# A change to a kernel

A Trainium2 kernel in raw Bass. Each change is traced through the code before it is run; then its result is given, and at the end why.

## The inputs

From the reference program:

~~~python
kernel_name = 'mk_pixart_resid_d4_seqx_r8_5deb8b'
~~~

The reference program's inputs, by name, type and shape:

~~~text
x: float32 [4, 512, 128]
ctx_1024: float32 [4, 77, 128]
condB_tau: float32 [4]
fside_BxS2_0: float32 [4, 77]
condB_pt: float32 [4]
_lenS2: int32 [4]
L0_xcond_Wq: float32 [128, 128]
L0_xcond_bq: float32 [128]
L0_xcond_Wk: float32 [128, 128]
L0_xcond_bk: float32 [128]
L0_xcond_Wv: float32 [128, 128]
L0_xcond_bv: float32 [128]
L0_xcond_Wo: float32 [128, 128]
L0_xcond_bo: float32 [128]
L0_ffn_router_w: float32 [128, 16]
L0_ffn_router_b: float32 [16]
L0_ffn_w1: float32 [16, 128, 256]
L0_ffn_b1: float32 [16, 256]
L0_ffn_w2: float32 [16, 256, 128]
L0_ffn_b2: float32 [16, 128]
L1_xcond_Wq: float32 [128, 128]
L1_xcond_bq: float32 [128]
L1_xcond_Wk: float32 [128, 128]
L1_xcond_bk: float32 [128]
L1_xcond_Wv: float32 [128, 128]
L1_xcond_bv: float32 [128]
L1_xcond_Wo: float32 [128, 128]
L1_xcond_bo: float32 [128]
L1_ffn_Wr: float32 [128, 8]
L1_ffn_br: float32 [8]
L1_ffn_W1: float32 [8, 128, 256]
L1_ffn_b1: float32 [8, 256]
L1_ffn_W2: float32 [8, 256, 128]
L1_ffn_b2: float32 [8, 128]
L2_xcond_W_a: float32 [128, 128]
L2_xcond_W_c: float32 [128, 256]
L2_ffn_in_proj_w: float32 [384, 128]
L2_ffn_in_proj_b: float32 [384]
L2_ffn_out_w: float32 [128, 128]
L2_ffn_out_b: float32 [128]
L2_ffn_ln1_g: float32 [128]
L2_ffn_ln1_b: float32 [128]
L2_ffn_router_w: float32 [8, 128]
L2_ffn_router_b: float32 [8]
L2_ffn_w1: float32 [8, 128, 128]
L2_ffn_b1: float32 [8, 128]
L2_ffn_w2: float32 [8, 128, 128]
L2_ffn_b2: float32 [8, 128]
L2_ffn_ln2_g: float32 [128]
L2_ffn_ln2_b: float32 [128]
L3_xcond_Wq: float32 [128, 128]
L3_xcond_bq: float32 [128]
L3_xcond_Wk: float32 [128, 128]
L3_xcond_bk: float32 [128]
L3_xcond_Wv: float32 [128, 128]
L3_xcond_bv: float32 [128]
L3_xcond_Wo: float32 [128, 128]
L3_xcond_bo: float32 [128]
L3_ffn_gate_w: float32 [16, 128]
L3_ffn_gate_bias: float32 [16]
L3_ffn_w1: float32 [16, 64, 128]
L3_ffn_w2: float32 [16, 128, 64]
L3_ffn_w3: float32 [16, 64, 128]
L3_ffn_ws1: float32 [64, 128]
L3_ffn_ws2: float32 [128, 64]
L3_ffn_ws3: float32 [64, 128]
~~~

## The kernel

This version passes the check below. Parts that the changes do not touch are left out, as marked.

~~~python
from contextlib import ExitStack
import numpy as np
import concourse.bass as bass
from concourse import mybir
from concourse.alu_op_type import AluOpType as ALU
F32 = mybir.dt.float32
BF16 = mybir.dt.bfloat16
U32 = mybir.dt.uint32
I32 = mybir.dt.int32
ACT = mybir.ActivationFunctionType
AX = mybir.AxisListType
P = 128
NB = 4
SQ = 512
TPB = SQ // P
NT = NB * TPB
SK = 77
CK = NB * SK
NH = 16
DK = P // NH
NG = 4
HPG = NH // NG
PAIRS = NH // 2
# ... lines 24 to 29 stand in the diff
NL = len(LAYERS)
ATTN_NO = {0: 0, 2: 1, 6: 2}
EXPERTS = {1: 16, 3: 8, 5: 8, 7: 16}
HIDDEN_CHUNKS = {1: 2, 3: 2, 5: 1}
GLU_PAIRS = 9
ROWS = {}
# ... lines 36 to 43 left out
for _name, _n in (("ident", 128), ("head_mask", HPG), ("low_rows", 1), ("high_rows", 1), ("pick_head", NH),
                  ("iota16", 16), ("iota77", SK), ("iota_col", 1)):
# ... lines 46 to 54 left out
SMALL = ("small0", "small1")
# ... lines 56 to 59 left out
class Slots:
    def __init__(self, made, read):
        self.made, self.read = made, read
        self.uses = dict.fromkeys(BANK, 0)
        self.turn = {}
        self.where = {}
    def take(self, job, kind):
        turn = self.turn.get(kind, 0)
        self.turn[kind] = turn + 1
        slot = kind[turn % len(kind)]
# ... lines 70 to 83 left out
def build(nc, A, out):
    with ExitStack() as ctx:
        def sb(name, shape, dt=F32):
            return ctx.enter_context(nc.sbuf_tensor("s_" + name, shape, dt))
        def sem(name):
            return ctx.enter_context(nc.semaphore(name))
        PS = ctx.enter_context(nc.psum_tensor("psum_all", [P, 8, 512], F32))
        X = sb("x_resid", [P, NT, P])
        XN = sb("x_normed", [P, NT, P])
        XT = sb("x_turned", [P, NB, SQ])
# ... lines 94 to 113 left out
        QKV = arena[:, 0:6144].rearrange("p (t s c) -> p t s c", t=NB, s=TPB)
        H5 = sb("h5", [P, NT, P])
        PV5 = w1[3][:, :, :].rearrange("p e c -> p (e c)")
        LCTX = w2[3][:, :, :, :].rearrange("p e c d -> p (e c d)").rearrange("p (t j d) -> p t j d", t=NB, j=TPB)
        stats = sb("stats", [P, TPB, 6])
# ... lines 119 to 129 left out
        keep = spare[:, 0:CK].rearrange("p (b s) -> p b s", b=NB)
        negm = spare[:, CK:2 * CK].rearrange("p (b s) -> p b s", b=NB)
        Eloc = spare[:, 2 * CK:3 * CK]
        Gc = spare[0:SK, 3 * CK:3 * CK + NB * P].rearrange("p (b d) -> p b d", b=NB)
        m5 = spare[:, 1536:2560].rearrange("p (a b c) -> p a b c", a=2, b=2)
        V2 = sb("v2", [SK, NB, NH, 32])
        tscale = sb("tscale", [P, NB])
        QS = 3
# ... lines 138 to 150 left out
        PROD = (arena[:, 6144:8192], hT[:, 0:2, :, :].rearrange("p a b c -> p (a b c)"))
        drow = hT[0:1, 0, :, :].rearrange("p a b -> p (a b)")[:, 0:3 * CK].rearrange("p (j s) -> p j s", j=3)
        dparts = hT[0:1, 1, 0, 0:3 * CK // 2].bitcast(BF16).rearrange("p (j s) -> p j s", j=3)
        LPT = T1[:, 0:2, :, :].rearrange("p a b c -> p (a b c)").bitcast(F32).rearrange("p (b c) -> p b c", b=NB)
        LS = (T2[:, 0:2, :, :].rearrange("p a b c -> p (a b c)").bitcast(F32)[:, 0:NB * TPB * SK]
# ... lines 156 to 166 left out
        r1 = sb("r1", [P, 4, TPB])
# ... lines 168 to 173 left out
        ident = consts[:, 0:128]
# ... lines 175 to 191 left out
        s_w = {k: sem(f"weights_loaded_{k}") for k in ("a", "m1", "m3", "m5", "m7", "loc")}
# ... lines 193 to 216 left out
        s_lg = sem("gauss_arg_ready")
        s_ge = sem("gauss_ready")
        s_gc = sem("gauss_context_ready")
        s_ls = sem("local_scores_ready")
        s_lx = sem("local_exps_ready")
        s_lp = sem("local_probs_ready")
# ... lines 223 to 228 stand in the diff
        s_actc = sem("act_chain")
        s_dve = [sem(f"dve_chain{i}") for i in range(NL + 1)]
        s_pv = sem("values_summed")
        s_yglu = sem("glu_summed")
        units = [(L, b) for L in range(NL) for b in range(NB)]
# ... lines 234 to 243 left out
            if b < NB - 1:
                return (L, b + 1)
            return (L + 1, 0) if L + 1 < NL and LAYERS[L + 1] not in (LOCAL, MHA) else None
        def ahead(u, n):
            L, b = u
# ... lines 249 to 257 stand in the diff
            L, b = u
            todo = []
            v = following(u)
            if v:
                todo += [(stage, *v) for stage in (("M0", "M1", "M2", "M3", "MT") if LAYERS[v[0]] == ATTN
                                                   else ("front", "R", "CT"))]
            v = ahead(u, 2)
            if v:
                todo += [(stage, *v) for stage in ("front", "Q")]
            v = ahead(u, 3)
            if v:
# ... lines 269 to 274 stand in the diff
            if LAYERS[L] == GLU:
                at = {"R": 2 if engine == "pe" else 3, "CT": 6 if engine == "pe" else 7}
                todo = [(at.get(x[1], x[0]), *x[1:]) for x in todo]
            return todo
        BEFORE = ([(stage, 0, 0) for stage in ("keys", "stats", "norm", "front", "Q", "values")]
                  + [(stage, 0, 1) for stage in ("stats", "norm", "front")]
                  + [(stage, 0, 0) for stage in ("M0", "M1", "M2", "M3", "MT")]
                  + [("Q", 0, 1), ("stats", 0, 2), ("norm", 0, 2)])
        norms = [("in", L, b) for stage, L, b in BEFORE if stage == "stats"]
        for L, b in units:
# ... lines 285 to 290 left out
            norms += [("in", *v) for _, stage, *v in plan((L, b), "dve")
                      if stage == "stats" or stage == "front" and LAYERS[v[0]] != MHA and LAYERS[v[0]] != ATTN]
# ... lines 293 to 310 left out
        def _(pe):
            def start(job, kind):
                slots.take(job, kind)
                w = slots.before(job)
                if w:
                    pe.wait_ge(*w)
                return slots.bank(job)
            def finish(job, ins):
                ins.then_inc(slots.is_made(job)[0], 1)
            def have(job):
                pe.wait_ge(*slots.is_read(job))
            def turn(job, src, ready, value):
                pe.wait_ge(ready, value)
                k = start(job, SMALL)
                for i in range(TPB):
                    mm = pe.transpose(PS[:, k, 128 * i:128 * i + 128], src[:, i, :], ident)
                finish(job, mm)
            def front(L, b):
                turn(("T", L, b), XN[:, TPB * b:TPB * b + TPB, :], s_xn, n_in[L, b])
# ... lines 330 to 336 left out
            def values(a):
                k = start(("V", a), SMALL)
                for b in range(NB):
                    mm = pe.matmul(PS[0:SK, k, 128 * b:128 * b + 128], ctxT[:, SK * b:SK * b + SK],
# ... lines 341 to 363 left out
            def turn_max(L, b):
# ... lines 365 to 367 left out
                for i in range(TPB):
                    mm = pe.transpose(PS[0:2 * NH, k, 128 * i:128 * i + 128], nmx2[:, u % 2, i, :], ident)
                finish(("MT", L, b), mm)
            def attn_unit(L, b, hook):
                u = n_attn[L, b]
                def scores(p):
                    k = start(("S", L, b, p), WIDE)
                    for y in range(2):
                        h = 2 * p + y
                        keys = slice(SK * b, SK * b + SK)
                        pe.matmul(PS[0:SK, k + y, :], KS1[:, h, keys], T1[:, u % QS, h // HPG, :],
                                  start=True, stop=False)
                        mm = pe.matmul(PS[0:SK, k + y, :], KS2[:, h, keys], T2[:, u % QS, h // HPG, :],
                                       start=False, stop=True)
                    finish(("S", L, b, p), mm)
# ... lines 383 to 389 left out
                for p in range(PAIRS):
                    if p % 2:
# ... lines 392 to 396 left out
                        for j in range(HPG):
                            mm = pe.matmul(PS[32 * j:32 * j + 32, k, :], V2[:, b, HPG * g + j, :],
# ... lines 399 to 402 left out
                        else:
                            mm.then_inc(s_pv, 1)
# ... lines 405 to 408 left out
            def attn_out(L, b):
                pe.wait_ge(s_prod, n_attn[L, b] + 1)
                k = start(("O", L, b), SMALL)
                for i in range(TPB):
                    mm = pe.matmul(PS[:, k, 128 * i:128 * i + 128], att[:, 5, 128 * i:128 * i + 128],
                                   wattn[:, ATTN_NO[L], 3, :], start=True, stop=True)
                finish(("O", L, b), mm)
            def route(L, b):
# ... lines 417 to 420 left out
                for i in range(TPB):
                    mm = pe.matmul(PS[:, k, 16 * i:16 * i + EXPERTS[L]], XT[:, b, 128 * i:128 * i + 128], rw[L],
                                   start=True, stop=True)
                finish(("R", L, b), mm)
            def turn_combine(L, b):
# ... lines 426 to 428 left out
                for i in range(TPB):
                    if LAYERS[L] == GLU:
                        mm = pe.transpose(PS[0:64, k, 128 * i:128 * i + 128], c7[:, b % 2, i, :], ident)
                    else:
                        mm = pe.transpose(PS[0:EXPERTS[L], k, 128 * i:128 * i + 128],
                                          C[:, TPB * b + i, 0:EXPERTS[L]], ident)
                finish(("CT", L, b), mm)
            def moe_unit(L, b, hook):
                E, NC = EXPERTS[L], HIDDEN_CHUNKS[L]
                pe.wait_ge(s_w[f"m{L}"], 16 * 3)
                def hidden(e):
                    k = start(("H", L, b, e), WIDE)
                    for c in range(NC):
                        mm = pe.matmul(PS[:, k + c, :], w1[L][:, e, 128 * c:128 * c + 128], XT[:, b, :],
# ... lines 443 to 445 left out
                have(("CT", L, b))
                k = start(("B2", L, b), ACC)
                for i in range(TPB):
                    mm = pe.matmul(PS[:, k, 128 * i:128 * i + 128], cT[0:E, b % 2, 128 * i:128 * i + 128],
                                   b2[L][:, :], start=True, stop=True)
                finish(("B2", L, b), mm)
                for e in range(E):
                    if e + 1 < E:
                        hidden(e + 1)
                    k = start(("Y", L, b, e), ACC)
                    have(("H", L, b, e))
                    hs = (E * b + e) % HS
                    for i in range(TPB):
                        for c in range(NC):
                            mm = pe.matmul(PS[:, k, 128 * i:128 * i + 128],
                                           hT[:, hs, c, 128 * i:128 * i + 128],
                                           w2[L][:, e, c, :], start=(c == 0), stop=(c == NC - 1))
                    finish(("Y", L, b, e), mm)
                    hook(e)
            def glu_unit(L, b, hook):
                pe.wait_ge(s_w["m7"], 16 * 3)
                pe.wait_ge(s_pick, 2)
                def hidden(p):
                    k = start(("H", L, b, p), WIDE)
                    pe.matmul(PS[:, k, :], w1[7][:, p, :], XT[:, b, :], start=True, stop=True)
                    finish(("H", L, b, p),
                           pe.matmul(PS[:, k + 1, :], w3_7[:, p, :], XT[:, b, :], start=True, stop=True))
                    have(("CT", L, b))
                    k = start(("CB", L, b, p), SMALL)
                    finish(("CB", L, b, p), pe.matmul(PS[:, k, :], pick7[:, 128 * p:128 * p + 128],
# ... lines 476 to 478 left out
                for p in range(GLU_PAIRS):
# ... lines 480 to 483 left out
                    have(("CB", L, b, p))
                    for i in range(TPB):
                        mm = pe.matmul(PS[:, k, 128 * i:128 * i + 128], gl[:, (GLU_PAIRS * b + p) % 3, 1, 128 * i:128 * i + 128],
                                       w2[7][:, p, :], start=(p == 0 and i == 0), stop=(p == GLU_PAIRS - 1),
                                       skip_group_check=True)
                    if p == GLU_PAIRS - 1:
                        finish(("Y", L, b), mm)
# ... lines 491 to 516 stand in the diff
                    k = start(("LC", b), SMALL)
                    finish(("LC", b), pe.matmul(PS[:, k, :], Gc[:, b, :], LPT[0:SK, b, :],
                                                start=True, stop=True))
                for b in range(NB):
                    have(("LC", b))
                    k = start(("LO", b), SMALL)
                    for i in range(TPB):
                        o = PS[:, k, 128 * i:128 * i + 128]
                        pe.matmul(o, hT[:, b % HS, b // HS, 128 * i:128 * i + 128], wloc[:, 1, :],
                                  start=True, stop=False)
                        mm = pe.matmul(o, XT[:, b, 128 * i:128 * i + 128], wloc[:, 2, :], start=False, stop=True)
                    finish(("LO", b), mm)
            def mha_layer(L):
                for b in range(NB):
                    front(L, b)
                pe.wait_ge(s_w["m5"], 16 * 3)
                for b in range(NB):
                    have(("T", L, b))
                for i in range(TPB):
                    for b in range(NB):
                        k = start(("QKV", b, i), SMALL)
                        finish(("QKV", b, i), pe.matmul(PS[:, k, 0:3 * P], XT[:, b, 128 * i:128 * i + 128],
                                                        win5[:, 0:3 * P], start=True, stop=True))
                pe.wait_ge(s_c5, TPB)
                for b in range(NB):
                    k = start(("AT", b), SMALL)
                    for i in range(TPB):
                        mm = pe.transpose(PS[:, k, 128 * i:128 * i + 128], LCTX[:, b, i, :], ident)
                    finish(("AT", b), mm)
                    have(("AT", b))
                    k = start(("AO", b), SMALL)
                    for i in range(TPB):
                        mm = pe.matmul(PS[:, k, 128 * i:128 * i + 128],
                                       hT[:, b % HS, b // HS, 128 * i:128 * i + 128],
                                       win5[:, 3 * P:4 * P], start=True, stop=True)
                    finish(("AO", b), mm)
# ... lines 553 to 556 left out
            def mha_front(L, b):
                turn(("T2", L, b), H5[:, TPB * b:TPB * b + TPB, :], s_h5, b + 1)
            def stage_of(stage, L, b):
                if stage in ("stats", "norm"):
                    pass
                elif stage == "keys":
                    pe.wait_ge(s_c, 16 * 2)
# ... lines 564 to 569 stand in the diff
                    project_q(L, b)
                elif stage == "MT":
                    turn_max(L, b)
                elif stage == "R":
                    route(L, b)
                elif stage == "CT":
# ... lines 576 to 580 left out
            for n, (L, b) in enumerate(units):
                if LAYERS[L] == LOCAL:
                    if b == 0:
                        local_layer(L)
# ... lines 585 to 587 left out
                todo = plan((L, b), "pe")
                prev = units[n - 1] if n and LAYERS[units[n - 1][0]] == ATTN else None
                def hook(step, early=False):
                    for at, stage, *v in todo:
                        if at != step:
                            continue
                        if LAYERS[L] == ATTN and stage[0] == "M" and stage != "MT":
                            max_scores(*v, int(stage[1]), range(NG // 2) if early else range(NG // 2, NG))
                        elif not early:
                            stage_of(stage, *v)
                    if early:
                        return
                    if step == OUT_AT and prev:
# ... lines 601 to 607 stand in the diff
        def _(dve):
            count = [0] * (NL + 1)
            stage = [0]
            routing = []
            def link(ins):
                j = stage[0]
                count[j] += 1
                ins.then_inc(s_dve[j], 1)
                dve.wait_ge(s_dve[j], count[j])
            def made(job):
                dve.wait_ge(*slots.is_made(job))
                return slots.bank(job)
            def read(job, ins):
                ins.then_inc(slots.is_read(job)[0], 1)
            def settled(job):
                dve.wait_ge(*slots.is_read(job))
            def norm_stats(which, L, b, src):
# ... lines 625 to 627 left out
                for i in range(TPB):
                    ins = dve.bn_stats(stats[:, i, :], src[:, i, :])
                link(ins)
                for i in range(TPB):
                    ins = dve.bn_aggr(mv[:, n % 2, i, :], stats[:, i, :])
                ins.then_inc(s_stat, 1)
            def norm_apply(which, L, b, src, dst):
# ... lines 635 to 637 left out
                for i in range(TPB):
                    ins = dve.tensor_scalar(dst[:, i, :], src[:, i, :], mv[:, n % 2, i, 0:1], rstd[:, n % 2, i:i + 1],
                                            ALU.subtract, ALU.mult)
# ... lines 641 to 646 left out
            def front_stats(L, b):
                if L == 0:
                    dve.wait_ge(s_x[b], 16)
                norm_stats("in", L, b, tiles(X, b))
            def front_apply(L, b):
                norm_apply("in", L, b, tiles(X, b), tiles(XN, b))
            def front(L, b):
                front_stats(L, b)
                front_apply(L, b)
            def delta_parts():
# ... lines 657 to 660 left out
                dve.tensor_tensor(dparts[:, 2, :], drow[:, 2, :], dparts[:, 1, :], ALU.subtract).then_inc(s_delta, 1)
# ... lines 662 to 677 left out
            def values(a):
# ... lines 679 to 682 left out
                for half in range(2):
                    for sub in range(2):
                        hs = slice(8 * half + 4 * sub, 8 * half + 4 * sub + 4)
                        c0 = 16 * half + 8 * sub
                        for b in range(NB):
                            ins = dve.tensor_tensor(V2[:, b, hs, c0:c0 + DK], v[:, b, hs, :], bias[:, hs, :], ALU.add)
# ... lines 689 to 694 left out
            def split_q(L, b):
# ... lines 696 to 702 left out
                read(("Q", L, b), dve.tensor_scalar(qf[:, :], PS[:, k, :], col(f"bq{ATTN_NO[L]}"), tscale[:, b:b + 1],
                                                    ALU.add, ALU.mult))
# ... lines 705 to 712 left out
                dve.tensor_tensor(q[:, 2, :], qr[:, :], q[:, 1, :], ALU.subtract).then_inc(s_q3, 1)
# ... lines 714 to 723 left out
            def max_parts(L, b):
# ... lines 725 to 730 left out
                dve.tensor_tensor(nmx2[:, u % 2, :, NH:2 * NH], m, nmxh[:, :, :], ALU.subtract).then_inc(s_nmx, 1)
# ... lines 732 to 739 left out
            def divide_heads(L, b):
# ... lines 741 to 744 left out
                dve.tensor_tensor(att[:, 5, :], att[:, 3, :], att[:, 2, :], ALU.mult).then_inc(s_prod, 1)
# ... lines 746 to 751 left out
            def spread(ap, n):
                return ap.unsqueeze(len(ap.shape)).to_broadcast(list(ap.shape) + [n])
            def over(ap, n):
                return ap.unsqueeze(1).to_broadcast([ap.shape[0], n] + list(ap.shape[1:]))
# ... lines 756 to 763 left out
            def chosen(dst, K, n):
                io = const("iota16")[:, 0:n]
                for i in range(TPB):
                    ins = dve.tensor_tensor(oh[:, i, 0:K, 0:n], over(io, K), spread(if8[:, i, 0:K], n), ALU.is_equal)
# ... lines 768 to 771 left out
            def logits_of(L, b):
                k = made(("R", L, b))
                E = EXPERTS[L]
                z = PS[:, k, 0:16 * TPB].rearrange("p (i e) -> p i e", i=TPB)[:, :, 0:E]
                read(("R", L, b), dve.tensor_tensor(lg[:, :, 0:E], z, over(row(f"rb{L}"), TPB), ALU.add))
                settled(("R", L, b))
                return lg[:, :, 0:E]
            def route_moe(L, b):
                E = EXPERTS[L]
# ... lines 781 to 787 left out
                dve.tensor_tensor(w, z, spread(v8[:, :, 0], E), ALU.subtract).then_inc(s_lr, 1)
# ... lines 789 to 798 left out
                dve.tensor_tensor(tiles(C, b)[:, :, 0:E], em, spread(r1[:, 1, :], E), ALU.mult).then_inc(s_cw, 1)
                dve.wait_ge(s_cw, n + 1)
            def route_mha(L, b):
                E = EXPERTS[L]
# ... lines 803 to 810 left out
            def route_glu(L, b):
                n = n_moe[L, b]
                dve.wait_ge(s_cw, n)
                dve.wait_ge(*slots.is_read(("R", L, b)))
# ... lines 815 to 823 left out
                sm = r16[:, 3, :, :]
                for i in range(TPB):
                    ins = dve.tensor_tensor(sm[:, i, :].rearrange("p (g e) -> p g e", g=4),
                                            s[:, i, :].rearrange("p (g e) -> p g e", g=4), spread(kg[:, i, :], 4), ALU.mult)
                link(ins)
                for i in range(TPB):
                    v = sm[:, i, :].rearrange("p (g e) -> p g e", g=4)
                    ins = dve.tensor_tensor(v, v, spread(kb[:, i, :], 4), ALU.add)
# ... lines 832 to 845 left out
                dve.tensor_tensor(d[:, :, 32:48], lg[:, :, :], c7h[:, 1, :, :], ALU.subtract).then_inc(s_cw, 1)
                dve.wait_ge(s_cw, n + 1)
            def moe_unit(L, b, hook):
                dst = H5 if L == 5 else X
                E = EXPERTS[L]
# ... lines 851 to 854 left out
                for e in range(E):
                    k = made(("Y", L, b, e))
                    settled(last)
                    for i in range(TPB):
                        t = TPB * b + i
                        ins = dve.scalar_tensor_tensor(dst[:, t, :], PS[:, k, 128 * i:128 * i + 128],
                                                       C[:, t, e:e + 1], dst[:, t, :], ALU.mult, ALU.add)
                    last = ("Y", L, b, e)
                    read(last, ins)
                    hook(e)
                settled(last)
                if L == 5:
# ... lines 867 to 869 left out
                    g, s = over(row("ln2_g"), TPB), over(row("ln2_b"), TPB)
                    link(dve.tensor_tensor(y, y, g, ALU.mult))
                    link(dve.tensor_tensor(y, y, s, ALU.add))
                    link(dve.tensor_tensor(tiles(X, b), tiles(X, b), y, ALU.add))
            def glu_unit(L, b, hook):
                for p in range(GLU_PAIRS):
# ... lines 876 to 878 left out
                    k = made(("H", L, b, p))
                    read(("H", L, b, p), dve.tensor_tensor(gl[:, x, 0, :], PS[:, k + 1, :], gl[:, x, 0, :], ALU.mult))
                    settled(("H", L, b, p))
                    k = made(("CB", L, b, p))
                    if n >= 3:
                        glu_summed(dve, n - 3)
                    read(("CB", L, b, p), dve.tensor_tensor(gl[:, x, 1, :], PS[:, k, :], gl[:, x, 0, :], ALU.mult))
                    hook(p)
                k = made(("Y", L, b))
                x = tiles(X, b)
                read(("Y", L, b), dve.tensor_tensor(x, PS[:, k, :].rearrange("p (i d) -> p i d", i=TPB), x, ALU.add))
            def window_prep():
# ... lines 891 to 895 left out
                link(dve.tensor_scalar(st, pt, WINDOW, 0.0, ALU.subtract, ALU.max))
                link(dve.tensor_scalar(lrow[:, 3, :], pt, WINDOW, None, ALU.add))
                link(dve.tensor_tensor(en, lrow[:, 3, :], lf, ALU.min))
                io = const("iota77")
                for b in range(NB):
                    ins = dve.tensor_scalar(negm[:, b, :], io, st[:, b:b + 1], None, ALU.is_ge)
                link(ins)
                for b in range(NB):
                    ins = dve.scalar_tensor_tensor(keep[:, b, :], io, en[:, b:b + 1], negm[:, b, :], ALU.is_le, ALU.mult)
                link(ins)
# ... lines 906 to 932 stand in the diff
                    link(dve.tensor_tensor(x, tiles(XN, b), x, ALU.add))
                    front_stats(L + 1, b)
                    if b:
# ... lines 936 to 977 stand in the diff
                    link(dve.tensor_tensor(h, h, over(row("ln1_g"), TPB), ALU.mult))
                    dve.tensor_tensor(h, h, over(row("ln1_b"), TPB), ALU.add).then_inc(s_h5, 1)
                    dve.wait_ge(s_h5, b + 1)
                for b in range(NB):
                    k = made(("AO", b))
                    dve.wait_ge(s_ob, b + 1)
                    h = tiles(H5, b)
                    read(("AO", b), dve.tensor_tensor(h, PS[:, k, :].rearrange("p (i d) -> p i d", i=TPB), tiles(XN, b), ALU.add))
                    settled(("AO", b))
# ... lines 987 to 989 left out
                for _ in route_mha(L, 0):
                    pass
                finish_h(NB - 1)
            def stage_of(stage, L, b):
                if stage == "stats":
                    front_stats(L, b)
                elif stage == "norm":
                    front_apply(L, b)
# ... lines 998 to 1003 stand in the diff
                elif stage == "values":
                    values(0)
                elif stage == "Q":
                    split_q(L, b)
                elif stage == "MT":
                    max_parts(L, b)
                elif stage == "R":
                    routing[:] = [{MOE: route_moe, MHA: route_mha, GLU: route_glu}[LAYERS[L]](L, b)]
                    next(routing[0], None)
                elif stage != "CT":
# ... lines 1014 to 1023 left out
            for n, (L, b) in enumerate(units):
                stage[0] = L
                if LAYERS[L] == LOCAL:
                    if b == 0:
                        local_layer(L)
# ... lines 1029 to 1031 left out
                todo = plan((L, b), "dve")
# ... lines 1033 to 1035 left out
                def hook(step):
                    if step == ADD_AT + (LAYERS[L] == GLU) and prev:
                        add_out(*prev)
                    if routing:
                        next(routing[0], None)
                    for at, *x in todo:
                        if at == step:
                            stage_of(*x)
                    if step == DIVIDE_AT and prev:
# ... lines 1045 to 1053 stand in the diff
                        hook(p)
                else:
                    {MOE: moe_unit, MHA: moe_unit, GLU: glu_unit}[LAYERS[L]](L, b, hook)
        @block.scalar
        def _(act):
            chain = [0]
            def made(job):
                act.wait_ge(*slots.is_made(job))
                return slots.bank(job)
            def read(job, ins):
                ins.then_inc(slots.is_read(job)[0], 1)
            def move(job, dst, src):
                k = made(job)
                read(job, nc.scalar.copy(dst, src(k)))
            def front(L, b):
                move(("T", L, b), XT[:, b, :], lambda k: PS[:, k, :])
            def place_max(L, b):
                u = n_attn[L, b]
                move(("MT", L, b), T2[96:128, u % QS, :, :],
                     lambda k: PS[0:2 * NH, k, :].unsqueeze(1).to_broadcast([2 * NH, NG, SQ]))
            def attn_unit(L, b, hook):
                u = n_attn[L, b]
                for p in range(PAIRS):
                    k = made(("S", L, b, p))
                    if PAIRS * u + p >= ES:
                        values_summed(act, PAIRS * u + p - ES)
                    read(("S", L, b, p), nc.scalar.activation(Eexp[:, (PAIRS * u + p) % ES, :, :], PS[0:SK, k:k + 2, :], ACT.Exp))
                    hook(p)
            def part_heads(L, b):
                u = n_attn[L, b]
                k = made(("PV", L, b, 0))
# ... lines 1085 to 1087 left out
                read(("PV", L, b, 0), nc.scalar.mul(att[:, 1, :], PS[:, k, :], const("low_rows")))
            def route(L, b):
                E = EXPERTS[L]
                if LAYERS[L] == GLU:
                    act.wait_ge(s_cw, n_moe[L, b])
                    k = made(("R", L, b))
                    read(("R", L, b), nc.scalar.activation(r16[:, 0, :, :], PS[:, k, 0:16 * TPB].rearrange("p (i e) -> p i e", i=TPB),
                                                           ACT.Sigmoid))
                elif LAYERS[L] == MOE:
                    act.wait_ge(s_lr, n_exp[L, b] + 1)
                    nc.scalar.activation(r16[:, 2, :, 0:E], r16[:, 0, :, 0:E], ACT.Exp).then_inc(s_le, 1)
            def turn_combine(L, b):
                if LAYERS[L] == GLU:
                    move(("CT", L, b), cT7[:, b % 2, :], lambda k: PS[0:64, k, :])
                else:
                    move(("CT", L, b), cT[0:EXPERTS[L], b % 2, :], lambda k: PS[0:EXPERTS[L], k, :])
            def moe_unit(L, b, hook):
                E, NC = EXPERTS[L], HIDDEN_CHUNKS[L]
                for e in range(E):
                    k = made(("H", L, b, e))
                    n = E * b + e
                    if n >= HS:
                        act.wait_ge(*slots.is_made(("Y", L, (n - HS) // E, (n - HS) % E)))
# ... lines 1111 to 1113 left out
                    read(("H", L, b, e), ins)
                    hook(e)
            def glu_unit(L, b, hook):
                for p in range(GLU_PAIRS):
                    n = GLU_PAIRS * b + p
                    k = made(("H", L, b, p))
                    if n >= 3:
                        m = n - 3
# ... lines 1122 to 1137 stand in the diff
                    k = made(("LO", b))
                    read(("LO", b), nc.scalar.activation(XN[:, TPB * b:TPB * b + TPB, :],
                                                         PS[:, k, :].rearrange("p (i d) -> p i d", i=TPB), ACT.Tanh))
            def mha_layer(L):
                for b in range(NB):
                    front(L, b)
                for j in range(TPB):
                    act.wait_ge(s_s5, j + 1)
                    sc = m5[:, j % 2, 0, :]
                    nc.scalar.activation(sc, sc, ACT.Exp, scale=ATT_SCALE).then_inc(s_e5, 1)
                for b in range(NB):
                    move(("AT", b), hT[:, b % HS, b // HS, :], lambda k: PS[:, k, :])
                    if b == NB - 2:
                        move(("T2", L, 0), XT[:, 0, :], lambda k: PS[:, k, :])
                turn_combine(L, 0)
# ... lines 1153 to 1158 stand in the diff
                    route(L, b)
                elif stage == "CT":
                    turn_combine(L, b)
            act.wait_ge(s_c, 16 * 2)
            nc.scalar.copy(KS2[96:128, :, :], const("pick_head")[96:128, :].unsqueeze(2).to_broadcast([32, NH, CK])).then_inc(s_pick, 1)
            for x in BEFORE:
                stage_of(*x)
                if x == ("Q", 0, 0):
# ... lines 1167 to 1173 left out
            for n, (L, b) in enumerate(units):
                if b == 0 and L:
                    if LAYERS[L - 1] == ATTN:
                        values_summed(act, PAIRS * n_attn[L - 1, NB - 1] + PAIRS - 1)
                    elif LAYERS[L - 1] in (MOE, MHA):
                        act.wait_ge(*slots.is_made(("Y", L - 1, NB - 1, EXPERTS[L - 1] - 1)))
                if LAYERS[L] == LOCAL:
                    if b == 0:
                        local_layer(L)
# ... lines 1183 to 1185 left out
                todo = plan((L, b), "act")
                prev = units[n - 1] if n and LAYERS[units[n - 1][0]] == ATTN else None
                def hook(step):
                    for at, *x in todo:
                        if at == step:
                            stage_of(*x)
                    if step == 5 and LAYERS[L] == ATTN:
# ... lines 1193 to 1195 left out
        def _(pool):
# ... lines 1197 to 1199 left out
            for half in range(2):
                for sub in range(2):
                    h0, c0 = 8 * half + 4 * sub, 16 - 16 * half + 8 * sub
                    for b in range(NB):
                        ins = pool.memset(V2[:, b, h0:h0 + 4, c0:c0 + DK], 1.0)
            ins.then_inc(s_pool0, 1)
# ... lines 1206 to 1211 stand in the diff
                        pool.wait_ge(s_pin, j + 1)
                        if j >= 2:
                            pool.wait_ge(s_s5, j - 1)
                        prod = PROD[j % 2].rearrange("p (t s c) -> p t s c", t=NB, s=NB)
                        for t in range(NB):
                            ins = pool.tensor_tensor(prod[:, t, :, :],
                                                     QKV[:, t, j, 0:P].unsqueeze(1).to_broadcast([P, NB, P]),
                                                     QKV[:, :, j, P:2 * P], ALU.mult)
                        ins.then_inc(s_p5, 1)
                        if j == 1:
                            for t in range(NB):
# ... lines 1223 to 1228 stand in the diff
                pool.tensor_tensor(rstd[:, n % 2, :], vare[:, n % 2, :], mhalf[:, :], ALU.pow).then_inc(s_rstd, 1)
                if which == "in" and LAYERS[L] == ATTN:
                    pool.wait_ge(s_xn, n_in[L, b])
                    x = X[:, TPB * b:TPB * b + TPB, :]
                    bo = row(f"bo{ATTN_NO[L]}").unsqueeze(1).to_broadcast([P, TPB, P])
                    pool.tensor_tensor(x, x, bo, ALU.add).then_inc(s_bo, 1)
        @block.sync
        def _(sp):
# ... lines 1237 to 1242 left out
            sp.dma_start(X[:, 0:TPB, :], xd[:, 0:TPB, :]).then_inc(s_x[0], 16)
# ... lines 1244 to 1247 left out
            for b in range(1, NB):
                sp.dma_start(X[:, TPB * b:TPB * b + TPB, :], xd[:, TPB * b:TPB * b + TPB, :]).then_inc(s_x[b], 16)
# ... lines 1250 to 1252 left out
            def place_keys(K, parts, done):
                for q, part in enumerate(parts):
                    place(lambda g: K[32 * q:32 * q + 32, HPG * g:HPG * g + HPG, :],
                          lambda g: KB[32 * g:32 * g + 32, part, :, :], done)
            def place_queries(u, T, parts, done):
                for q, part in enumerate(parts):
                    place(lambda g: T[32 * q:32 * q + 32, u % QS, g, :],
# ... lines 1260 to 1273 left out
            for j in range(3):
                sp.dma_start(KS1[96 + j:97 + j, :, :], dparts[:, j, :].unsqueeze(1).to_broadcast([1, NH, CK])).then_inc(s_drow, 16)
# ... lines 1276 to 1292 left out
            sp.wait_ge(s_c5, TPB)
# ... lines 1294 to 1299 left out
            for b in range(NB):
                sp.wait_ge(*slots.is_read(("Y", 7, b)))
                sp.dma_start(od[:, TPB * b:TPB * b + TPB, :], X[:, TPB * b:TPB * b + TPB, :]).then_inc(s_out, 16)
# ... lines 1303 to 1337 left out
    for L in (0, 1, 3):
# ... lines 1339 to 1343 left out
    for L, n, k1, k2, kb in ((1, 0, "w1", "w2", "b2"), (3, 1, "W1", "W2", "b2")):
# ... lines 1345 to 1380 left out
~~~

## The check

Each version is built for the chip and then run in the instruction-level simulator with its race detector on. The run must end, and the outputs must be finite and agree with the reference within bounds. A version can fail by a data race, a semaphore race, a deadlock, NaN or inf, wrong values, a read of memory that it has not written, or a refusal by the build. The simulator fills memory that was never written with NaN and refuses most reads of bytes that still belong to an earlier tile.

## Change 1, to the kernel above

~~~diff
--- before.py
+++ after.py
@@ -24,6 +24,7 @@
 EPS = 1e-5
 ATT_SCALE = float(np.float32(1.0) / np.sqrt(np.float32(DK)))
 BIG = 1e30
+POOL_FROM = 2
 WINDOW, DEV_POW, MASKED = 16.0, 128.0, 1e9
 ATTN, MOE, LOCAL, MHA, GLU = "attn", "moe", "local", "mha", "glu"
 LAYERS = [ATTN, MOE, ATTN, MOE, LOCAL, MHA, ATTN, GLU]
@@ -223,6 +224,8 @@
         s_p5 = sem("qk_products_ready")
         s_s5 = sem("mha_shifted_ready")
         s_e5 = sem("mha_exps_ready")
+        s_pr5 = sem("mha_probs_ready")
+        s_pv5 = sem("mha_pool_values_ready")
         s_c5 = sem("mha_ctx_ready")
         s_h5 = sem("h_ready")
         s_pin = sem("qkv_ready")
@@ -249,9 +252,12 @@
             v = (L, b + n) if b + n < NB else (L + 1, b + n - NB)
             return v if v[0] < NL and LAYERS[v[0]] == ATTN else None
         PLACES = {
-            "pe": {"stats": 0, "norm": 0, "front": 1, "turn": 0, "Q": 2, "M0": 0, "M1": 1, "M2": 2, "M3": 3, "MT": 5, "R": 3, "CT": 7},
-            "dve": {"stats": 6, "norm": 7, "front": 0, "turn": 0, "Q": 2, "M0": 0, "M1": 1, "M2": 2, "M3": 3, "MT": 3, "R": 3, "CT": 6},
-            "act": {"stats": 0, "norm": 0, "front": 2, "turn": 1, "Q": 3, "M0": 0, "M1": 0, "M2": 0, "M3": 0, "MT": 7, "R": 3, "CT": 7},
+            "pe": {"LE": 2, "LS0": 3, "LN0": 0, "LT0": 6, "LS1": 0, "LN1": 0, "LT1": 3, "LS2": 4, "LN2": 0, "LT2": 7,
+                   "stats": 0, "norm": 0, "front": 1, "turn": 0, "Q": 2, "M0": 0, "M1": 1, "M2": 2, "M3": 3, "MT": 5, "R": 3, "CT": 7},
+            "dve": {"LE": 2, "LS0": 3, "LN0": 5, "LT0": 0, "LS1": 1, "LN1": 2, "LT1": 0, "LS2": 5, "LN2": 6, "LT2": 0,
+                    "stats": 6, "norm": 7, "front": 0, "turn": 0, "Q": 2, "M0": 0, "M1": 1, "M2": 2, "M3": 3, "MT": 3, "R": 3, "CT": 6},
+            "act": {"LE": 3, "LS0": 4, "LN0": 0, "LT0": 7, "LS1": 1, "LN1": 0, "LT1": 4, "LS2": 5, "LN2": 0, "LT2": 7,
+                    "stats": 0, "norm": 0, "front": 2, "turn": 1, "Q": 3, "M0": 0, "M1": 0, "M2": 0, "M3": 0, "MT": 7, "R": 3, "CT": 7},
         }
         DIVIDE_AT, OUT_AT, ADD_AT = 3, 7, 7
         def plan(u, engine):
@@ -269,6 +275,10 @@
                 todo += [("stats", *v), ("norm", *v)]
             if L + 1 < NL and LAYERS[L + 1] == LOCAL and b:
                 todo += [("front", L + 1, b - 1)]
+                for c in {2: (0,), 3: (1, 2)}.get(b, ()):
+                    todo += [(stage + str(c), L + 1, c) for stage in ("LS", "LN", "LT")]
+                if b == 2:
+                    todo += [("LE", L + 1, 0)]
             todo = [(PLACES[engine]["turn" if x[0] == "front" and LAYERS[x[1]] == ATTN else x[0]], *x) for x in todo]
             todo.sort(key=lambda x: x[0])
             todo = [(x[0] * steps_of(u[0]) // 8, *x[1:]) for x in todo]
@@ -491,26 +501,29 @@
                     else:
                         mm.then_inc(s_yglu, 1)
                     hook(p)
-            def local_layer(L):
+            def turn_context():
                 pe.wait_ge(s_w["loc"], 16)
+                pe.wait_ge(s_lg, 1)
                 k = start(("E4",), SMALL)
                 finish(("E4",), pe.matmul(PS[:, k, 0:CK], wloc[:, 0, :], ctxT[:, :], start=True, stop=True))
-                for b in range(NB):
-                    if b == NB - 1:
-                        front(L, b)
-                    have(("T", L, b))
-                    have(("E4",))
-                    k = start(("LS", b), SMALL)
-                    for i in range(TPB):
-                        mm = pe.matmul(PS[:, k, SK * i:SK * i + SK], XT[:, b, 128 * i:128 * i + 128],
-                                       Eloc[:, SK * b:SK * b + SK], start=True, stop=True)
-                    finish(("LS", b), mm)
-                for b in range(NB):
-                    pe.wait_ge(s_lp, b + 1)
-                    k = start(("LT", b), SMALL)
-                    for i in range(TPB):
-                        mm = pe.transpose(PS[0:SK, k, 128 * i:128 * i + 128], LS[:, b, i, :], ident)
-                    finish(("LT", b), mm)
+            def local_scores(L, b):
+                have(("T", L, b))
+                have(("E4",))
+                k = start(("LS", b), SMALL)
+                for i in range(TPB):
+                    mm = pe.matmul(PS[:, k, SK * i:SK * i + SK], XT[:, b, 128 * i:128 * i + 128],
+                                   Eloc[:, SK * b:SK * b + SK], start=True, stop=True)
+                finish(("LS", b), mm)
+            def turn_local(L, b):
+                pe.wait_ge(s_lp, b + 1)
+                k = start(("LT", b), SMALL)
+                for i in range(TPB):
+                    mm = pe.transpose(PS[0:SK, k, 128 * i:128 * i + 128], LS[:, b, i, :], ident)
+                finish(("LT", b), mm)
+            def local_layer(L):
+                front(L, NB - 1)
+                local_scores(L, NB - 1)
+                turn_local(L, NB - 1)
                 pe.wait_ge(s_gc, 1)
                 for b in range(NB):
                     have(("LT", b))
@@ -564,6 +577,9 @@
                     keys(0)
                 elif stage == "values":
                     values(0)
+                elif stage[0] == "L":
+                    {"E": lambda L, b: turn_context(), "S": local_scores, "N": lambda L, b: None,
+                     "T": turn_local}[stage[1]](L, b)
                 elif stage == "front":
                     (mha_front if LAYERS[L] == MHA else front)(L, b)
                 elif stage == "Q":
@@ -601,7 +617,7 @@
                         attn_out(*prev)
                     if step == 3 and (L, b) == (1, 2):
                         k_prep(1)
-                    if step == 3 and (L, b) == (3, 1):
+                    if step == 1 and (L, b) == (3, 1):
                         k_prep(2)
                 {ATTN: attn_unit, MOE: moe_unit, MHA: moe_unit, GLU: glu_unit}[LAYERS[L]](L, b, hook)
         @block.vector
@@ -906,27 +922,30 @@
                 link(dve.tensor_scalar(negm[:, :, :], keep[:, :, :], MASKED, MASKED, ALU.mult, ALU.subtract))
                 link(dve.tensor_scalar(gau[:, 0, :], row("pt", SK), const("iota_col", SK), None, ALU.subtract))
                 dve.tensor_tensor(gau[:, 1, :], gau[:, 0, :], gau[:, 0, :], ALU.mult).then_inc(s_lg, 1)
-            def local_layer(L):
+            def gauss_context():
                 dve.wait_ge(s_ge, 1)
                 for b in range(NB):
                     ins = dve.tensor_scalar(Gc[:, b, :], ctxN[:, b, :], gau[:, 2, b:b + 1], None, ALU.mult)
                 ins.then_inc(s_gc, 1)
+            def local_scores(L, b):
+                k = made(("LS", b))
+                s = LS[:, b, :, :]
+                read(("LS", b), dve.tensor_tensor(s, PS[:, k, 0:TPB * SK].rearrange("p (i s) -> p i s", i=TPB),
+                                                  over(keep[:, b, :], TPB), ALU.mult))
+                settled(("LS", b))
+                link(dve.tensor_tensor(s, s, over(negm[:, b, :], TPB), ALU.add))
+                link(dve.tensor_reduce(r1[:, 0, :], s, AX.X, ALU.max))
+                dve.tensor_tensor(s, s, spread(r1[:, 0, :], SK), ALU.subtract).then_inc(s_ls, 1)
+            def local_probs(L, b):
+                s = LS[:, b, :, :]
+                dve.wait_ge(s_lx, b + 1)
+                link(dve.tensor_reduce(r1[:, 1, :], s, AX.X, ALU.add))
+                link(dve.reciprocal(r1[:, 2, :], r1[:, 1, :]))
+                dve.tensor_tensor(s, s, spread(r1[:, 2, :], SK), ALU.mult).then_inc(s_lp, 1)
+            def local_layer(L):
                 front(L, NB - 1)
-                for b in range(NB):
-                    k = made(("LS", b))
-                    s = LS[:, b, :, :]
-                    read(("LS", b), dve.tensor_tensor(s, PS[:, k, 0:TPB * SK].rearrange("p (i s) -> p i s", i=TPB),
-                                                      over(keep[:, b, :], TPB), ALU.mult))
-                    settled(("LS", b))
-                    link(dve.tensor_tensor(s, s, over(negm[:, b, :], TPB), ALU.add))
-                    link(dve.tensor_reduce(r1[:, 0, :], s, AX.X, ALU.max))
-                    dve.tensor_tensor(s, s, spread(r1[:, 0, :], SK), ALU.subtract).then_inc(s_ls, 1)
-                for b in range(NB):
-                    s = LS[:, b, :, :]
-                    dve.wait_ge(s_lx, b + 1)
-                    link(dve.tensor_reduce(r1[:, 1, :], s, AX.X, ALU.add))
-                    link(dve.reciprocal(r1[:, 2, :], r1[:, 1, :]))
-                    dve.tensor_tensor(s, s, spread(r1[:, 2, :], SK), ALU.mult).then_inc(s_lp, 1)
+                local_scores(L, NB - 1)
+                local_probs(L, NB - 1)
                 for b in range(NB):
                     dve.wait_ge(*slots.is_read(("LO", b)))
                     x = tiles(X, b)
@@ -936,42 +955,60 @@
                         front_apply(L + 1, b - 1)
                 front_apply(L + 1, NB - 1)
             def mha_layer(L):
-                for i in range(TPB):
+                def project(i):
                     for b in range(NB):
                         k = made(("QKV", b, i))
                         read(("QKV", b, i), dve.tensor_tensor(QKV[:, b, i, :], PS[:, k, 0:3 * P], row("in_b"), ALU.add))
                     settled(("QKV", NB - 2, i))
                     settled(("QKV", NB - 1, i))
                     dve.engine_nop().then_inc(s_pin, 1)
-                for j in range(TPB):
+                pv = PV5.rearrange("p (t s c) -> p t s c", t=NB, s=NB)
+                def parts(j):
+                    sc4 = m5[:, j % 2, 0, :].rearrange("p (t s h) -> p t s h", t=NB, s=NB)
+                    mx, sm, rs = (m5[:, j % 2, 1, 64 * x:64 * x + 64].rearrange("p (t h) -> p t h", t=NB)
+                                  for x in range(3))
+                    return sc4, mx, sm, rs
+                def scores(j):
+                    sc4, mx, _, _ = parts(j)
                     dve.wait_ge(s_p5, j + 1)
-                    sc = m5[:, j % 2, 0, :]
-                    link(dve.tensor_reduce(sc, PROD[j % 2].rearrange("p (x d) -> p x d", d=DK), AX.X, ALU.add))
-                    sc4 = sc.rearrange("p (t s h) -> p t s h", t=NB, s=NB)
-                    mx = m5[:, j % 2, 1, 0:NB * NH].rearrange("p (t h) -> p t h", t=NB)
+                    link(dve.tensor_reduce(m5[:, j % 2, 0, :], PROD[j % 2].rearrange("p (x d) -> p x d", d=DK), AX.X, ALU.add))
                     link(dve.tensor_reduce(mx, sc4.rearrange("p t s h -> p t h s"), AX.X, ALU.max))
                     for t in range(NB):
                         ins = dve.tensor_tensor(sc4[:, t, :, :], sc4[:, t, :, :], over(mx[:, t, :], NB), ALU.subtract)
                     ins.then_inc(s_s5, 1)
+                def probs(j):
+                    sc4, _, sm, rs = parts(j)
                     dve.wait_ge(s_e5, j + 1)
-                    sm = m5[:, j % 2, 1, 64:128].rearrange("p (t h) -> p t h", t=NB)
-                    rs = m5[:, j % 2, 1, 128:192].rearrange("p (t h) -> p t h", t=NB)
                     link(dve.tensor_reduce(sm, sc4.rearrange("p t s h -> p t h s"), AX.X, ALU.add))
                     link(dve.reciprocal(rs, sm))
                     for t in range(NB):
                         ins = dve.tensor_tensor(sc4[:, t, :, :], sc4[:, t, :, :], over(rs[:, t, :], NB), ALU.mult)
-                    link(ins)
-                    pv = PV5.rearrange("p (t s c) -> p t s c", t=NB, s=NB)
-                    for t in range(NB):
+                    ins.then_inc(s_pr5, 1)
+                    dve.wait_ge(s_pr5, j + 1)
+                def weighted_values(j):
+                    sc4, _, _, _ = parts(j)
+                    for t in range(POOL_FROM):
                         for s in range(NB):
                             ins = dve.tensor_tensor(pv[:, t, s, :].rearrange("p (h d) -> p h d", h=NH),
                                                     spread(sc4[:, t, s, :], DK),
                                                     QKV[:, s, j, 2 * P:3 * P].rearrange("p (h d) -> p h d", h=NH), ALU.mult)
                     link(ins)
                     for t in range(NB):
+                        if t == POOL_FROM:
+                            dve.wait_ge(s_pv5, j + 1)
                         ins = dve.tensor_reduce(LCTX[:, t, j, :], pv[:, t, :, :].rearrange("p s c -> p c s"), AX.X, ALU.add)
                     ins.then_inc(s_c5, 1)
                     dve.wait_ge(s_c5, j + 1)
+                project(0)
+                project(1)
+                scores(0)
+                project(2)
+                project(3)
+                for j in range(TPB):
+                    probs(j)
+                    if j + 1 < TPB:
+                        scores(j + 1)
+                    weighted_values(j)
                 def finish_h(b):
                     h = tiles(H5, b)
                     norm_apply("ln1", L, b, h, h)
@@ -998,6 +1035,9 @@
                 elif stage == "front":
                     if LAYERS[L] in (MOE, GLU, LOCAL):
                         front(L, b)
+                elif stage[0] == "L":
+                    {"E": lambda L, b: gauss_context(), "S": local_scores, "N": local_probs,
+                     "T": lambda L, b: None}[stage[1]](L, b)
                 elif stage == "keys":
                     dve.wait_ge(s_c, 16 * 2)
                     keys(0)
@@ -1045,9 +1085,9 @@
                         divide_heads(*prev)
                     if step == 3 and (L, b) == (1, 2):
                         k_prep(1)
-                    if step == 3 and (L, b) == (3, 1):
+                    if step == 1 and (L, b) == (3, 1):
                         k_prep(2)
-                    if step == 3 and (L, b) == (3, 2):
+                    if step == 1 and (L, b) == (3, 2):
                         window_prep()
                 if LAYERS[L] == ATTN:
                     for p in range(PAIRS):
@@ -1122,16 +1162,19 @@
                         act.wait_ge(*slots.is_read(("CB", L, m // GLU_PAIRS, m % GLU_PAIRS)))
                     nc.scalar.activation(gl[:, n % 3, 0, :], PS[:, k, :], ACT.Silu).then_inc(s_sil, 1)
                     hook(p)
-            def local_layer(L):
+            def gauss():
                 act.wait_ge(s_lg, 1)
                 nc.scalar.activation(gau[:, 2, :], gau[:, 1, :], ACT.Exp, scale=-1.0 / DEV_POW).then_inc(s_ge, 1)
                 move(("E4",), Eloc, lambda k: PS[:, k, 0:CK])
+            def local_exps(L, b):
+                act.wait_ge(s_ls, b + 1)
+                nc.scalar.activation(LS[:, b, :, :], LS[:, b, :, :], ACT.Exp).then_inc(s_lx, 1)
+            def turn_local(L, b):
+                move(("LT", b), LPT[0:SK, b, :], lambda k: PS[0:SK, k, :])
+            def local_layer(L):
                 front(L, NB - 1)
-                for b in range(NB):
-                    act.wait_ge(s_ls, b + 1)
-                    nc.scalar.activation(LS[:, b, :, :], LS[:, b, :, :], ACT.Exp).then_inc(s_lx, 1)
-                for b in range(NB):
-                    move(("LT", b), LPT[0:SK, b, :], lambda k: PS[0:SK, k, :])
+                local_exps(L, NB - 1)
+                turn_local(L, NB - 1)
                 for b in range(NB):
                     move(("LC", b), hT[:, b % HS, b // HS, :], lambda k: PS[:, k, :])
                 for b in range(NB):
@@ -1153,6 +1196,8 @@
             def stage_of(stage, L, b):
                 if stage == "front":
                     move(("T2" if LAYERS[L] == MHA else "T", L, b), XT[:, b, :], lambda k: PS[:, k, :])
+                elif stage[0] == "L":
+                    {"E": lambda L, b: gauss(), "S": local_exps, "N": lambda L, b: None, "T": turn_local}[stage[1]](L, b)
                 elif stage == "MT":
                     place_max(L, b)
                 elif stage == "R":
@@ -1206,6 +1251,18 @@
             pool.memset(T1[96:128, :, :, :], 1.0).then_inc(s_pool0, 1)
             pool.wait_ge(s_pool0, 4)
             pool.wait_ge(s_rows, 16 * 4)
+            def weighted_values(j):
+                pool.wait_ge(s_pr5, j + 1)
+                if j:
+                    pool.wait_ge(s_c5, j)
+                pv = PV5.rearrange("p (t s c) -> p t s c", t=NB, s=NB)
+                for t in range(POOL_FROM, NB):
+                    for s in range(NB):
+                        prob = m5[:, j % 2, 0, 16 * (NB * t + s):16 * (NB * t + s) + 16]
+                        ins = pool.tensor_tensor(pv[:, t, s, :].rearrange("p (h d) -> p h d", h=NH),
+                                                 prob.unsqueeze(2).to_broadcast([P, NH, DK]),
+                                                 QKV[:, s, j, 2 * P:3 * P].rearrange("p (h d) -> p h d", h=NH), ALU.mult)
+                ins.then_inc(s_pv5, 1)
             for n, (which, L, b) in enumerate(norms):
                 if (which, L, b) == ("ln1", 5, 0):
                     for j in range(TPB):
@@ -1223,6 +1280,9 @@
                                 x = XN[:, TPB * t:TPB * t + TPB, :]
                                 pool.tensor_tensor(x, x, row("out_b").unsqueeze(1).to_broadcast([P, TPB, P]),
                                                    ALU.add).then_inc(s_ob, 1)
+                        if j:
+                            weighted_values(j - 1)
+                    weighted_values(TPB - 1)
                 pool.wait_ge(s_stat, n + 1)
                 pool.tensor_scalar(vare[:, n % 2, :], mv[:, n % 2, :, 1], EPS, None, ALU.add).then_inc(s_vare, 1)
                 pool.wait_ge(s_vare, n + 1)
~~~

### Trace

1. Hunks in order.
 - Constant `POOL_FROM = 2`.
 - Two semaphores, `s_pr5` and `s_pv5`.
 - `PLACES` gains LE, LS0..2, LN0..2, LT0..2 for pe, dve and act.
 - `plan` adds those stages in units (3,2) and (3,3), the units of layer 3 before LOCAL layer 4.
 - PE `local_layer` is split into `turn_context`, `local_scores`, `turn_local` (SMALL banks, Eloc, LS, XT). `turn_context` gains `pe.wait_ge(s_lg, 1)`.
 - PE and DVE `stage_of` dispatch on "L". `k_prep(2)` and `window_prep` move from step 3 to step 1.
 - DVE `local_layer` is split into `gauss_context`, `local_scores`, `local_probs` (keep, negm, r1, LS, Gc).
 - DVE `mha_layer` is re-pipelined (m5, PV5, QKV).
 - ACT is split into `gauss`, `local_exps`, `turn_local` (gau, Eloc, LS, LPT).
 - Pool takes `weighted_values` for t = 2, 3.

2. Per-engine order in unit (3,2). `following` gives (3,3), so the list starts front, R, CT of (3,3). Then come `("front", 4, 1)`, LS0, LN0, LT0, and last `("LE", 4, 0)`. `todo.sort(key=lambda x: x[0])` is stable, so equal places keep that order. Layer 3 has 8 experts; `steps_of` is not printed, but its scaling is monotone and keeps the sorted order.
 - PE: LN0 (0), front(3,3), front(4,1) (1), LE (2), R, LS0 (3), LT0 (6), CT (7).
 - DVE: front(3,3), front(4,1), LT0 (0), LE (2), R (3), LS0 (3), LN0 (5), CT (6).
 - ACT: LN0 (0), front(3,3), front(4,1) (2), R (3), LE (3), LS0 (4), CT, LT0 (7).
On ACT, R and LE tie at 3 and R comes first. On DVE, LE at 2 comes before R at 3.

3. Does PE's new wait on `s_lg` stall for ever? PE reaches LE at hook(2), after issuing Y for e = 2 and H for e = 3. The increment is the last line of `window_prep`, run by DVE at step 1 of (3,2), after Y for e = 1. PE has already issued that Y, so this wait is met.

4. Is `gauss_context` on DVE met at step 2? Its first line is `dve.wait_ge(s_ge, 1)`. The only printed increment is in ACT's `gauss`: `nc.scalar.activation(gau[:, 2, :], ... ).then_inc(s_ge, 1)`. ACT runs `gauss` as LE, after R of (3,3), so R must be followed on ACT. For MOE, `route` does `act.wait_ge(s_lr, n_exp[L, b] + 1)` and then the Exp.
Who increments `s_lr`? `route_moe` on DVE: `dve.tensor_tensor(w, z, ...).then_inc(s_lr, 1)`. It is a generator, created and first advanced by stage "R" on DVE, which in this unit stands after LE.

5. Numbers, in case an earlier increment meets the wait. MOE layers 1 and 3 have four units each, in order (1,0)..(1,3), (3,0)..(3,3). If `n_exp` counts them from 0, (3,3) is 7 and ACT waits for 8. Before DVE's R of (3,3), seven `route_moe` calls have run, so `s_lr` is 7 at most. The initialising lines of `n_exp` are left out, but `+ 1` on a count is the form that asks for this unit's own increment. The R of layer 5 is later still, so it cannot supply the missing one.

6. Could ACT run `gauss` ahead of its wait? The engines have their own instruction streams, and the PSUM page of the Trainium skill calls ScalarE and VectorE queues strict FIFO. A wait ahead of `gauss` on ACT's stream therefore holds it. `if at == step: stage_of(*x)` emits R then LE with no reorder. DVE likewise cannot go past its wait on `s_ge` to R.
The cycle is: DVE at LE waits for `s_ge`; ACT has not reached `gauss`, because it waits for `s_lr` = 8; the eighth increment is in DVE's R, after its LE. Nothing outside the two streams increments either semaphore in the printed lines. In the old code `gauss` and the `s_ge` wait both sat in `local_layer`, after all R stages of layer 3, so no such ring arose.

7. Does anything stop the run earlier? In unit (3,1) the plan adds only the old front(4,0); `k_prep(2)` moves to step 1 on PE and DVE alike. The body of `k_prep` and what else lies in `spare` are left out, so a hazard there cannot be judged. `window_prep` runs at step 1 of (3,2), just before the ring. LS lies over `T2[:, 0:2]`, which layer 2 read: DVE's first LS write waits on a PE matmul after those reads, and the PE page says matmuls complete in order.

8. MHA pipeline, met later. Pool order is products 0, products 1, weighted 0, products 2, weighted 1, products 3, weighted 2, weighted 3. DVE runs scores 0, probs 0, scores 1, weighted 0. Products 1 needs `s_pin` 2, from project(1). Weighted 0 needs `s_pr5` 1, from probs(0). DVE's wait for `s_pv5` 1 follows. Products 2 needs `s_s5` 1. No ring shows.
For j = 1 Pool rewrites `pv` only after `s_c5` 1. scores(2) rewrites `m5[0]` after DVE waited for `s_pv5` 1, so Pool's reads of it are over. Pool touches only SBUF, which is legal.

9. Weighing. The ring in steps 4 to 6 occurs on every schedule, and comes in layer 3, before the new local and MHA work. No race found precedes it; the left-out parts of `spare` and `k_prep` remain an uncertainty. The forecast is that the run stops in unit (3,2), with DVE waiting on `s_ge` and ACT waiting on `s_lr`.

Verdict before the run: it deadlocks (chance of passing: 4 in 100).

### Result

The version deadlocked.

~~~text
DeadlockException: Deadlock detected!
simulate(): machine quiescent with 24 timeline(s) still parked — deadlock:
  core 0 I-2396: parked on SemWait { wait: SyncWait { sync_type: semaphore, id: 108, ant_name: Some("read_small0"), wait_mode: sem_ge_imm, wait_value: Some(96), wait_reg: None }, receive_overhead_ns: 12 }
  core 0 I-5897: parked on SemWait { wait: SyncWait { sync_type: semaphore, id: 179, ant_name: Some("gauss_ready"), wait_mode: sem_ge_imm, wait_value: Some(1), wait_reg: None }, receive_overhead_ns: 7 }
  core 0 I-8433: parked on SemWait { wait: SyncWait { sync_type: semaphore, id: 173, ant_name: Some("logits_ready"), wait_mode: sem_ge_imm, wait_value: Some(8), wait_reg: None }, receive_overhead_ns: 8 }
  core 0 I-9034: parked on SemWait { wait: SyncWait { sync_type: semaphore, id: 129, ant_name: Some("mean_var_ready"), wait_mode: sem_ge_imm, wait_value: Some(19), wait_reg: None }, receive_overhead_ns: 35 }
[cut]
~~~

## Trying a fix

Steps 4 to 6 found this ring: `gauss_ready` >= 1 is DVE's wait in `gauss_context`, and `logits_ready` >= 8 is ACT's in `route`. The message is cut. The fix has ACT issue LE before R; delaying DVE's LE alone would leave E4 behind R.

~~~diff
--- before.py
+++ after.py
@@ -257,5 +257,5 @@
             "dve": {"LE": 2, "LS0": 3, "LN0": 5, "LT0": 0, "LS1": 1, "LN1": 2, "LT1": 0, "LS2": 5, "LN2": 6, "LT2": 0,
                     "stats": 6, "norm": 7, "front": 0, "turn": 0, "Q": 2, "M0": 0, "M1": 1, "M2": 2, "M3": 3, "MT": 3, "R": 3, "CT": 6},
-            "act": {"LE": 3, "LS0": 4, "LN0": 0, "LT0": 7, "LS1": 1, "LN1": 0, "LT1": 4, "LS2": 5, "LN2": 0, "LT2": 7,
+            "act": {"LE": 2, "LS0": 4, "LN0": 0, "LT0": 7, "LS1": 1, "LN1": 0, "LT1": 4, "LS2": 5, "LN2": 0, "LT2": 7,
                     "stats": 0, "norm": 0, "front": 2, "turn": 1, "Q": 3, "M0": 0, "M1": 0, "M2": 0, "M3": 0, "MT": 7, "R": 3, "CT": 7},
         }
~~~

At place 2 ACT runs both fronts, then `gauss` and the E4 copy, and only then R. `gauss` needs `s_lg` from DVE's step 1 and E4 from PE's step 2, so DVE passes `s_ge` and reaches R. Two risks remain: `route_moe` may keep `r1` across a yield while `local_scores` or `local_probs` rewrites it, and left-out aliases of `spare` may race with the earlier Eloc write. A pass is somewhat more likely than not. Chance of passing: 64 in 100.

The patched version passed the check.

The pass confirms that issuing ACT's LE before R opens the ring, and no second fault showed; the patched version was not run on a chip. It cures the fault with one number and gives up no printed part of the change: ACT merely issues `gauss` and the E4 copy ahead of R. The forecast's doubts about `r1` and `spare` rested on left-out lines; the check found neither. The run does not show that ACT's LE had to be the one to move: if DVE's LE came after its R, E4 would still stand behind ACT's R, but whether that closes a ring depends on where `route_moe` yields before its `s_lr` increment, and those lines are left out.

## Why change 1 failed

A wait holds everything behind it in its engine's stream, so two engines must not each wait for a stage that the other has placed behind its own wait. In `plan` the step decides that order and, at a tie, the order of adding. The old code ran both gauss halves in `local_layer`, after every layer 3 R, which kept them apart. The hang page of the Trainium skill lists unsatisfiable waits as a cause of hangs, so a chip would hang too.

The trace in hindsight. The forecast was right. Steps 2, 4 and 5 decided it and hold. Step 5 rested on the unprinted start of `n_exp`; the printed `wait_value: Some(8)` settles it. Step 2 assumed that `steps_of` keeps the order; the two parked waits agree. Step 7's doubt about `spare` and `k_prep` did not come first in the failing run, and the patched version passed with those lines unchanged. The failing run does not test step 8's account of the MHA pipeline, but the patched version carries that code unchanged and passed.

To carry over. When a change interleaves stages of a later layer into per-engine step tables, write out each engine's sorted order, ties included, and check that no engine waits for another's stage ahead of its own stage that the other engine is waiting for.
